# Rescheduled steady-state step: interleaving of lookups, row sums, pair products and activations across the tensor, vector and scalar engines

A Trainium2 kernel in raw Bass, reviewed for correctness before it was run.

## The reference

~~~python
import numpy as np
import jax
import jax.numpy as jnp
def _softmax(x, axis=-1):
    return jax.nn.softmax(x, axis=axis)
def _gelu(x):
    return jax.nn.gelu(x, approximate=True)
def _silu(x):
    return jax.nn.silu(x)
def _sigmoid(x):
    return jax.nn.sigmoid(x)
def _layernorm(x, axis=-1, eps=1e-05):
    m = jnp.mean(x, axis=axis, keepdims=True)
    v = jnp.var(x, axis=axis, keepdims=True)
    return (x - m) / jnp.sqrt(v + eps)
def _scatter_add(tgt, idx, src, axis=0):
    return tgt.at[idx].add(src)
def _segment_sum(src, seg, n):
    return jax.ops.segment_sum(src, seg, n)
kernel_name = 'mk_dlrm_tower_d1_rec_r8_83852e'
def setup_inputs(seed: int=0):
    np.random.seed(seed)
    _w = jnp.asarray
    def _rec_inputs():
        import jax
        import jax.numpy as jnp
        _tk = jax.random.key(seed)
        dense_ctx = jax.random.normal(jax.random.fold_in(_tk, 190), (2048, 16), jnp.float32)
        ids = jnp.stack([jax.random.randint(jax.random.fold_in(_tk, 200 + f), (2048,), 0, v, jnp.int32) for f, v in enumerate([125000, 1000, 1250, 1000, 125000, 125000, 1250, 12500, 12500, 12500, 1000, 1250, 1000, 12500, 12500, 1250, 1000, 12500, 1250, 1000, 1000, 1000, 1250, 1000, 1000, 12500, 1250, 1000, 1000, 1000, 1000, 1000, 1000, 1000, 1250, 12500, 1000, 1000, 1000])], axis=1)
        tbl_0 = 0.05 * jax.random.normal(jax.random.fold_in(_tk, 500 + 0), (125000, 64), jnp.float32)
        tbl_1 = 0.05 * jax.random.normal(jax.random.fold_in(_tk, 500 + 1), (1000, 64), jnp.float32)
        tbl_2 = 0.05 * jax.random.normal(jax.random.fold_in(_tk, 500 + 2), (1250, 64), jnp.float32)
        tbl_3 = 0.05 * jax.random.normal(jax.random.fold_in(_tk, 500 + 3), (1000, 64), jnp.float32)
        tbl_4 = 0.05 * jax.random.normal(jax.random.fold_in(_tk, 500 + 4), (125000, 64), jnp.float32)
        tbl_5 = 0.05 * jax.random.normal(jax.random.fold_in(_tk, 500 + 5), (125000, 64), jnp.float32)
        tbl_6 = 0.05 * jax.random.normal(jax.random.fold_in(_tk, 500 + 6), (1250, 64), jnp.float32)
        tbl_7 = 0.05 * jax.random.normal(jax.random.fold_in(_tk, 500 + 7), (12500, 64), jnp.float32)
        tbl_8 = 0.05 * jax.random.normal(jax.random.fold_in(_tk, 500 + 8), (12500, 64), jnp.float32)
        tbl_9 = 0.05 * jax.random.normal(jax.random.fold_in(_tk, 500 + 9), (12500, 64), jnp.float32)
        tbl_10 = 0.05 * jax.random.normal(jax.random.fold_in(_tk, 500 + 10), (1000, 64), jnp.float32)
        tbl_11 = 0.05 * jax.random.normal(jax.random.fold_in(_tk, 500 + 11), (1250, 64), jnp.float32)
        tbl_12 = 0.05 * jax.random.normal(jax.random.fold_in(_tk, 500 + 12), (1000, 64), jnp.float32)
        tbl_13 = 0.05 * jax.random.normal(jax.random.fold_in(_tk, 500 + 13), (12500, 64), jnp.float32)
        tbl_14 = 0.05 * jax.random.normal(jax.random.fold_in(_tk, 500 + 14), (12500, 64), jnp.float32)
        tbl_15 = 0.05 * jax.random.normal(jax.random.fold_in(_tk, 500 + 15), (1250, 64), jnp.float32)
        tbl_16 = 0.05 * jax.random.normal(jax.random.fold_in(_tk, 500 + 16), (1000, 64), jnp.float32)
        tbl_17 = 0.05 * jax.random.normal(jax.random.fold_in(_tk, 500 + 17), (12500, 64), jnp.float32)
        tbl_18 = 0.05 * jax.random.normal(jax.random.fold_in(_tk, 500 + 18), (1250, 64), jnp.float32)
        tbl_19 = 0.05 * jax.random.normal(jax.random.fold_in(_tk, 500 + 19), (1000, 64), jnp.float32)
        tbl_20 = 0.05 * jax.random.normal(jax.random.fold_in(_tk, 500 + 20), (1000, 64), jnp.float32)
        tbl_21 = 0.05 * jax.random.normal(jax.random.fold_in(_tk, 500 + 21), (1000, 64), jnp.float32)
        tbl_22 = 0.05 * jax.random.normal(jax.random.fold_in(_tk, 500 + 22), (1250, 64), jnp.float32)
        tbl_23 = 0.05 * jax.random.normal(jax.random.fold_in(_tk, 500 + 23), (1000, 64), jnp.float32)
        tbl_24 = 0.05 * jax.random.normal(jax.random.fold_in(_tk, 500 + 24), (1000, 64), jnp.float32)
        tbl_25 = 0.05 * jax.random.normal(jax.random.fold_in(_tk, 500 + 25), (12500, 64), jnp.float32)
        tbl_26 = 0.05 * jax.random.normal(jax.random.fold_in(_tk, 500 + 26), (1250, 64), jnp.float32)
        tbl_27 = 0.05 * jax.random.normal(jax.random.fold_in(_tk, 500 + 27), (1000, 64), jnp.float32)
        tbl_28 = 0.05 * jax.random.normal(jax.random.fold_in(_tk, 500 + 28), (1000, 64), jnp.float32)
        tbl_29 = 0.05 * jax.random.normal(jax.random.fold_in(_tk, 500 + 29), (1000, 64), jnp.float32)
        tbl_30 = 0.05 * jax.random.normal(jax.random.fold_in(_tk, 500 + 30), (1000, 64), jnp.float32)
        tbl_31 = 0.05 * jax.random.normal(jax.random.fold_in(_tk, 500 + 31), (1000, 64), jnp.float32)
        tbl_32 = 0.05 * jax.random.normal(jax.random.fold_in(_tk, 500 + 32), (1000, 64), jnp.float32)
        tbl_33 = 0.05 * jax.random.normal(jax.random.fold_in(_tk, 500 + 33), (1000, 64), jnp.float32)
        tbl_34 = 0.05 * jax.random.normal(jax.random.fold_in(_tk, 500 + 34), (1250, 64), jnp.float32)
        tbl_35 = 0.05 * jax.random.normal(jax.random.fold_in(_tk, 500 + 35), (12500, 64), jnp.float32)
        tbl_36 = 0.05 * jax.random.normal(jax.random.fold_in(_tk, 500 + 36), (1000, 64), jnp.float32)
        tbl_37 = 0.05 * jax.random.normal(jax.random.fold_in(_tk, 500 + 37), (1000, 64), jnp.float32)
        tbl_38 = 0.05 * jax.random.normal(jax.random.fold_in(_tk, 500 + 38), (1000, 64), jnp.float32)
        _rk = jax.random.fold_in(_tk, 7)
        W_top1 = 0.0363456 * jax.random.normal(jax.random.fold_in(_tk, 801), (757, 512), jnp.float32)
        W_top2 = 0.0441942 * jax.random.normal(jax.random.fold_in(_tk, 802), (512, 256), jnp.float32)
        W_top3 = 0.0625 * jax.random.normal(jax.random.fold_in(_tk, 803), (256, 1), jnp.float32)
        b_top1 = jnp.zeros((512,), jnp.float32)
        b_top2 = jnp.zeros((256,), jnp.float32)
        return (dense_ctx, ids, tbl_0, tbl_1, tbl_2, tbl_3, tbl_4, tbl_5, tbl_6, tbl_7, tbl_8, tbl_9, tbl_10, tbl_11, tbl_12, tbl_13, tbl_14, tbl_15, tbl_16, tbl_17, tbl_18, tbl_19, tbl_20, tbl_21, tbl_22, tbl_23, tbl_24, tbl_25, tbl_26, tbl_27, tbl_28, tbl_29, tbl_30, tbl_31, tbl_32, tbl_33, tbl_34, tbl_35, tbl_36, tbl_37, tbl_38, W_top1, b_top1, W_top2, b_top2, W_top3)
    dense_ctx, ids, tbl_0, tbl_1, tbl_2, tbl_3, tbl_4, tbl_5, tbl_6, tbl_7, tbl_8, tbl_9, tbl_10, tbl_11, tbl_12, tbl_13, tbl_14, tbl_15, tbl_16, tbl_17, tbl_18, tbl_19, tbl_20, tbl_21, tbl_22, tbl_23, tbl_24, tbl_25, tbl_26, tbl_27, tbl_28, tbl_29, tbl_30, tbl_31, tbl_32, tbl_33, tbl_34, tbl_35, tbl_36, tbl_37, tbl_38, W_top1, b_top1, W_top2, b_top2, W_top3 = _rec_inputs()
    def _L0_rec_setup():
        import jax, jax.numpy as jnp
        import numpy as np
        NUM_FIELDS = 39
        _ROW, _COL = np.triu_indices(NUM_FIELDS, k=1)
        key = jax.random.key(seed)
        x = jax.random.normal(key, (2048, NUM_FIELDS, 64), dtype=jnp.float32)
        return {'x': x}
    _L0_rec_all = _L0_rec_setup()
    _L0_rec_in = {k: v for k, v in _L0_rec_all.items() if k in ()}
    del _L0_rec_all
    return {'dense_ctx': dense_ctx, 'ids': ids, 'tbl_0': tbl_0, 'tbl_1': tbl_1, 'tbl_2': tbl_2, 'tbl_3': tbl_3, 'tbl_4': tbl_4, 'tbl_5': tbl_5, 'tbl_6': tbl_6, 'tbl_7': tbl_7, 'tbl_8': tbl_8, 'tbl_9': tbl_9, 'tbl_10': tbl_10, 'tbl_11': tbl_11, 'tbl_12': tbl_12, 'tbl_13': tbl_13, 'tbl_14': tbl_14, 'tbl_15': tbl_15, 'tbl_16': tbl_16, 'tbl_17': tbl_17, 'tbl_18': tbl_18, 'tbl_19': tbl_19, 'tbl_20': tbl_20, 'tbl_21': tbl_21, 'tbl_22': tbl_22, 'tbl_23': tbl_23, 'tbl_24': tbl_24, 'tbl_25': tbl_25, 'tbl_26': tbl_26, 'tbl_27': tbl_27, 'tbl_28': tbl_28, 'tbl_29': tbl_29, 'tbl_30': tbl_30, 'tbl_31': tbl_31, 'tbl_32': tbl_32, 'tbl_33': tbl_33, 'tbl_34': tbl_34, 'tbl_35': tbl_35, 'tbl_36': tbl_36, 'tbl_37': tbl_37, 'tbl_38': tbl_38, 'W_top1': W_top1, 'b_top1': b_top1, 'W_top2': W_top2, 'b_top2': b_top2, 'W_top3': W_top3}
def reference(dense_ctx, ids, tbl_0, tbl_1, tbl_2, tbl_3, tbl_4, tbl_5, tbl_6, tbl_7, tbl_8, tbl_9, tbl_10, tbl_11, tbl_12, tbl_13, tbl_14, tbl_15, tbl_16, tbl_17, tbl_18, tbl_19, tbl_20, tbl_21, tbl_22, tbl_23, tbl_24, tbl_25, tbl_26, tbl_27, tbl_28, tbl_29, tbl_30, tbl_31, tbl_32, tbl_33, tbl_34, tbl_35, tbl_36, tbl_37, tbl_38, W_top1, b_top1, W_top2, b_top2, W_top3):
    import jax
    import jax.numpy as jnp
    def _L0_rec_ref(x):
        import jax, jax.numpy as jnp
        import numpy as np
        NUM_FIELDS = 39
        _ROW, _COL = np.triu_indices(NUM_FIELDS, k=1)
        s = jnp.sum(x, axis=-1)
        return s[:, _ROW] * s[:, _COL]
    e = jnp.stack([tbl_0[ids[:, 0]], tbl_1[ids[:, 1]], tbl_2[ids[:, 2]], tbl_3[ids[:, 3]], tbl_4[ids[:, 4]], tbl_5[ids[:, 5]], tbl_6[ids[:, 6]], tbl_7[ids[:, 7]], tbl_8[ids[:, 8]], tbl_9[ids[:, 9]], tbl_10[ids[:, 10]], tbl_11[ids[:, 11]], tbl_12[ids[:, 12]], tbl_13[ids[:, 13]], tbl_14[ids[:, 14]], tbl_15[ids[:, 15]], tbl_16[ids[:, 16]], tbl_17[ids[:, 17]], tbl_18[ids[:, 18]], tbl_19[ids[:, 19]], tbl_20[ids[:, 20]], tbl_21[ids[:, 21]], tbl_22[ids[:, 22]], tbl_23[ids[:, 23]], tbl_24[ids[:, 24]], tbl_25[ids[:, 25]], tbl_26[ids[:, 26]], tbl_27[ids[:, 27]], tbl_28[ids[:, 28]], tbl_29[ids[:, 29]], tbl_30[ids[:, 30]], tbl_31[ids[:, 31]], tbl_32[ids[:, 32]], tbl_33[ids[:, 33]], tbl_34[ids[:, 34]], tbl_35[ids[:, 35]], tbl_36[ids[:, 36]], tbl_37[ids[:, 37]], tbl_38[ids[:, 38]]], axis=1)
    z = _L0_rec_ref(e)
    z = z.reshape(z.shape[0], -1)
    h = jnp.concatenate([z, dense_ctx], axis=1)
    h = jnp.maximum(h @ W_top1 + b_top1, 0.0)
    h = jnp.maximum(h @ W_top2 + b_top2, 0.0)
    y = h @ W_top3
    return y
_drawn_inputs = setup_inputs
def setup_inputs(seed=0):
    import zlib
    import numpy as np
    out = dict(_drawn_inputs(seed))
    spreads = {'b_top1': (0.0, 0.1), 'b_top2': (0.0, 0.1)}
    factors = {}
    for name, (base, spread) in spreads.items():
        noise = np.random.default_rng([zlib.crc32(name.encode()), seed]).standard_normal(out[name].shape)
        drawn = base * np.exp(spread * noise) if base else spread * noise
        out[name] = jnp.asarray(drawn.astype(out[name].dtype))
    for name, factor in factors.items():
        out[name] = (out[name] * factor).astype(out[name].dtype)
    return out
~~~

## The kernel before

This version passed the check below.

~~~python
from contextlib import ExitStack
import concourse.bass as bass
from concourse import mybir
ALU = mybir.AluOpType
ACT = mybir.ActivationFunctionType
AX = mybir.AxisListType
F32 = mybir.dt.float32
BF16 = mybir.dt.bfloat16
F32R = mybir.dt.float32r
I32 = mybir.dt.int32
FIRST = 0
P = 128
BATCH = 2048
CHUNK = 512
CHUNKS = BATCH // CHUNK
TILES = CHUNK // P
DIM = 64
FIELDS = 39
DENSE = 16
VOCAB = [125000, 1000, 1250, 1000, 125000, 125000, 1250, 12500, 12500, 12500, 1000, 1250, 1000, 12500, 12500,
         1250, 1000, 12500, 1250, 1000, 1000, 1000, 1250, 1000, 1000, 12500, 1250, 1000, 1000, 1000, 1000,
         1000, 1000, 1000, 1250, 12500, 1000, 1000, 1000]
SHELVES = 125
SPLIT = 112
W8, W10, WMID = 8, 10, 100
F8 = [f for f in range(FIELDS) if VOCAB[f] == SHELVES * W8]
F10 = [f for f in range(FIELDS) if VOCAB[f] == SHELVES * W10]
EARLY = F8 + F10
LARGE = [f for f in range(FIELDS) if VOCAB[f] > SHELVES * WMID]
MIDDLE = [f for f in range(FIELDS) if VOCAB[f] == SHELVES * WMID]
NMID = 3
LATE = LARGE + MIDDLE
ORDER = EARLY + LATE
NE, NL = len(EARLY), len(LATE)
NFETCH = NL - NMID
NHOT = NE + NMID
LANE = 32
PER_GROUP = P // LANE
GROUPS = NE // PER_GROUP
GROUP_W = [W8 if ORDER[g * PER_GROUP] in F8 else W10 for g in range(GROUPS)]
G8 = GROUP_W.count(W8)
BATCHES = [(0, 3), (3, G8), (G8, GROUPS)]
PARTS = 3
RE, RL = PARTS * NE, PARTS * NL
PIECE = 25
PIECES = WMID // PIECE
STAGES = 4
PAIRS = FIELDS * (FIELDS - 1) // 2
EARLY_PAIRS = NE * (NE - 1) // 2
KCH = 6
KROWS = [P, P, EARLY_PAIRS - 2 * P, P, P, PAIRS - EARLY_PAIRS + DENSE - 2 * P]
H1, H2 = 512, 256
M1, M2 = H1 // P, H2 // P
ROUND = 12582912.0
QR_ROWS = CHUNKS * NHOT
C_PART, C_J8, C_J10, C_INV, C_OFF, C_NEGW = range(6)
O_SUM = 0
O_E1 = O_SUM + GROUPS * RE
O_E2 = O_E1 + KCH * P
O_L1 = O_E2 + 3 * P
O_L2 = O_L1 + P
O_ID = O_L2 + 3 * P
O_SLOT = O_ID + P
NCONST = O_SLOT + WMID
MID_STEPS = [1, 3, 5, 7]
GROUP_STEPS = [8, 9, 10, 12, 13, 14, 16]
SUM_STEPS = GROUP_STEPS[1:] + [17]
ROW_STEPS = [0, 2, 4]
PIECE_STEP = 17
ZRING = 3
def build_tower(nc, ids_rows, ids_cols, dense_t, tab8, tab10, late_tables, w1, w2, columns, fconst, bconst, out):
    assert EARLY_PAIRS <= 3 * P and sum(KROWS) == w1.shape[0] and QR_ROWS <= P
    with ExitStack() as ctx:
        def sb(name, shape, dt):
            return ctx.enter_context(nc.sbuf_tensor(name, shape, dt))
        def ps(name):
            return ctx.enter_context(nc.psum_tensor(name, [P, CHUNK], F32))
        def sem(name):
            return ctx.enter_context(nc.semaphore(name))
        shelf_dram = nc.dram_tensor("shelf_scratch", (CHUNKS, NHOT, CHUNK), BF16, kind="Internal").ap()
        slot_dram = nc.dram_tensor("slot_scratch", (CHUNKS, NHOT, CHUNK), BF16, kind="Internal").ap()
        fc = sb("fc", [P, 6], F32)
        bc = sb("bc", [P, NCONST], BF16)
        shelf_h = sb("shelf_h", [QR_ROWS, CHUNK], BF16)
        slot_h = sb("slot_h", [QR_ROWS, CHUNK], BF16)
        idc = sb("idc", [P, CHUNKS * TILES * NL], I32)
        idx = sb("idx", [P, TILES, NL], I32)
        mid_shelf = sb("mid_shelf", [P, CHUNKS * TILES, NMID], F32)
        mid_slot = sb("mid_slot", [P, CHUNKS * TILES * NMID], F32)
        stage = sb("stage", [P, STAGES, PER_GROUP * W10 * DIM], F32)
        tsum = sb("tsum", [P, NE, W10], F32)
        trest = sb("trest", [P, NE, W10], F32)
        tparts = sb("tparts", [P, NE, LANE], BF16)
        msum = sb("msum", [P, NMID, WMID], F32)
        mrest = sb("mrest", [P, NMID, WMID], F32)
        mparts = sb("mparts", [P, NMID, PARTS, WMID], BF16)
        shelf_b = sb("shelf_b", [P, NHOT, CHUNK], BF16)
        slot_b = sb("slot_b", [P, GROUPS, CHUNK], BF16)
        onehot = sb("onehot", [P, NHOT, CHUNK], BF16)
        picked = sb("picked", [P, GROUPS, CHUNK], BF16)
        mid_picked = sb("mid_picked", [P, NMID, WMID], F32)
        rows = sb("rows", [P, TILES, NL, DIM], F32)
        rsum = sb("rsum", [P, TILES, NL], F32)
        rrest = sb("rrest", [P, 2, TILES, NL], F32)
        rparts = sb("rparts", [P, TILES, PARTS, NL], BF16)
        s_early = sb("s_early", [RE, CHUNK], BF16)
        s_late = sb("s_late", [RL, CHUNK], BF16)
        factor = sb("factor", [P, CHUNK], F32)
        z = sb("z", [P, CHUNK], F32)
        idr = factor[0:QR_ROWS, :].bitcast(I32)
        shelf_f = z[0:QR_ROWS, :]
        z_hi = sb("z_hi", [P, ZRING, CHUNK], F32R)
        z_lo = sb("z_lo", [P, ZRING, CHUNK], F32R)
        dense = sb("dense", [DENSE, CHUNK], F32)
        w1_hi = sb("w1_hi", [P, KCH, H1], F32R)
        w1_lo = sb("w1_lo", [P, KCH, H1], F32R)
        w2_sb = sb("w2_sb", [P, M1, H2], F32)
        cols = sb("cols", [P, 2 * M2 + M1], F32)
        w3_sb, b1_sb, b2_sb = cols[:, 0:M2], cols[:, M2:M2 + M1], cols[:, M2 + M1:]
        hidden = sb("hidden", [P, M1 + M2, CHUNK], F32)
        w1_raw = hidden
        h1, h2 = hidden[:, 0:M1, :], hidden[:, M1:, :]
        y_sb = sb("y_sb", [1, CHUNK], F32)
        look = ps("look")
        early = ps("early")
        pa = ps("pa")
        pb = ps("pb")
        ph = [ps(f"ph{m}") for m in range(M1)]
        FIRST_BANKS = [look, ph[3]]
        SPREAD_BANKS = ph[0:3]
        sum_w = bc[:, O_SUM:O_E1].rearrange("p (g s) -> p g s", g=GROUPS)
        ident = bc[:, O_ID:O_ID + P]
        slots = bc[:, O_SLOT:NCONST]
        ids_in = sem("ids_in")
        consts_in = sem("consts_in")
        bconst_in = sem("bconst_in")
        idc_in = sem("idc_in")
        dense_in = sem("dense_in")
        w1_in = sem("w1_in")
        w2_in = sem("w2_in")
        w1_rounded = sem("w1_rounded")
        w1_split = sem("w1_split")
        stage_in = [sem(f"stage_in{i}") for i in range(STAGES)]
        stage_summed = sem("stage_summed")
        shelf_calc = sem("shelf_calc")
        shelf_spread = sem("shelf_spread")
        shelf_copied = sem("shelf_copied")
        shelf_ready = sem("shelf_ready")
        slot_ready = sem("slot_ready")
        mid_calc = sem("mid_calc")
        scratch_shelf = sem("scratch_shelf")
        scratch_slot = sem("scratch_slot")
        shelf_in = [sem(f"shelf_in{g}") for g in range(GROUPS + 1)]
        slot_in = [sem(f"slot_in{n}") for n in range(PER_GROUP)]
        zeroed = sem("zeroed")
        table_split = sem("table_split")
        tparts_ready = sem("tparts_ready")
        mid_split = sem("mid_split")
        mparts_ready = sem("mparts_ready")
        onehot_ready = sem("onehot_ready")
        mid_onehot_ready = sem("mid_onehot_ready")
        looked_up = sem("looked_up")
        picked_ready = sem("picked_ready")
        mid_looked_up = sem("mid_looked_up")
        mid_ready = sem("mid_ready")
        idx_ready = sem("idx_ready")
        rows_in = [sem(f"rows_in{t}") for t in range(TILES)]
        rows_summed = [sem(f"rows_summed{t}") for t in range(TILES)]
        row_split = sem("row_split")
        rparts_ready = sem("rparts_ready")
        early_acc = sem("early_acc")
        early_ready = sem("early_ready")
        late_acc = sem("late_acc")
        late_ready = sem("late_ready")
        selected = sem("selected")
        factor_ready = sem("factor_ready")
        z_product = sem("z_product")
        dense_placed = sem("dense_placed")
        z_hi_ready = sem("z_hi_ready")
        z_lo_ready = sem("z_lo_ready")
        h1_acc = sem("h1_acc")
        h1_ready = sem("h1_ready")
        h2_acc = sem("h2_acc")
        h2_ready = sem("h2_ready")
        y_acc = sem("y_acc")
        y_ready = sem("y_ready")
        y_out = sem("y_out")
        block = ctx.enter_context(nc.Block())
        @block.sync
        def _(sp):
            sp.dma_start(idr[:, :], ids_rows).then_inc(ids_in, 16)
            sp.dma_start(fc[:, :], fconst).then_inc(consts_in, 16)
            def to_stage(use, n, src):
                if use >= STAGES:
                    sp.wait_ge(stage_summed, use - STAGES + 1)
                for a, b in ((0, SPLIT), (SPLIT, SHELVES)):
                    sp.dma_start(stage[a:b, use % STAGES, 0:n], src[a:b, :]).then_inc(stage_in[use % STAGES], 16)
            def load_group(g):
                n = PER_GROUP * GROUP_W[g] * DIM
                to_stage(g, n, tab8[:, g * n:(g + 1) * n] if g < G8 else tab10[:, (g - G8) * n:(g - G8 + 1) * n])
            def load_shelves(c, first, last):
                for g in range(first, last):
                    a, b = g * PER_GROUP, min((g + 1) * PER_GROUP, NHOT)
                    sp.dma_start(shelf_b[:, a:b, :],
                                 shelf_dram[bass.ds(c, 1), a:b, :].rearrange("c f n -> c (f n)").partition_broadcast(P)
                                 ).then_inc(shelf_in[g], 16)
            def load_slots(c):
                for lane in range(PER_GROUP):
                    sp.dma_start(slot_b[lane * LANE:(lane + 1) * LANE, :, :],
                                 slot_dram[bass.ds(c, 1), 0:NE, :].rearrange("c (g l) n -> l c g n", l=PER_GROUP)[lane]
                                 .partition_broadcast(LANE)).then_inc(slot_in[lane], 16)
            load_group(0)
            load_group(1)
            sp.wait_ge(slot_ready, 1)
            sp.dma_start(slot_dram.rearrange("c f n -> (c f) n"), slot_h[:, :]).then_inc(scratch_slot, 16)
            load_group(2)
            load_group(3)
            sp.dma_start(shelf_dram.rearrange("c f n -> (c f) n"), shelf_h[:, :]).then_inc(scratch_shelf, 16)
            sp.wait_ge(scratch_slot, 16)
            load_slots(0)
            for g in range(STAGES, GROUPS):
                load_group(g)
            a = 0
            for k in range(KCH):
                for r0, r1 in ((0, SPLIT), (SPLIT, KROWS[k])):
                    sp.dma_start(w1_raw[r0:r1, k, :], w1[a + r0:a + r1, :]).then_inc(w1_in, 16)
                a += KROWS[k]
            sp.dma_start(w2_sb[:, :, :], w2.rearrange("(k p) n -> p k n", p=P)).then_inc(w2_in, 16)
            sp.wait_ge(scratch_shelf, 16)
            sp.wait_ge(onehot_ready, GROUPS)
            load_shelves(1, 0, GROUPS + 1)
            for i in range(NMID):
                for q in range(PIECES):
                    src = late_tables[NFETCH + i].rearrange("(q r) d -> q (r d)", q=SHELVES)
                    to_stage(GROUPS + i * PIECES + q, PIECE * DIM, src[:, q * PIECE * DIM:(q + 1) * PIECE * DIM])
                if i == 0:
                    sp.wait_ge(picked_ready, GROUPS)
                    load_slots(1)
            with sp.Fori(2, CHUNKS) as c:
                sp.wait_ge(onehot_ready, c * GROUPS)
                load_shelves(c, 0, GROUPS)
                sp.wait_ge(mid_onehot_ready, c - 1)
                load_shelves(c, GROUPS, GROUPS + 1)
                sp.wait_ge(picked_ready, c * GROUPS)
                load_slots(c)
        @block.gpsimd
        def _(pool):
            pool.dma_start(idc[:, :], ids_cols).then_inc(idc_in, 16)
            pool.wait_ge(idc_in, 16)
            def fetch(c, t, fields):
                pool.tensor_copy(idx[:, t, 0:fields], idc[:, bass.ds((c * TILES + t) * NL, fields)]
                                 ).then_inc(idx_ready, 1)
                pool.wait_ge(idx_ready, c * TILES + t + 1)
                pool.nop(nofuse=True)
                for k in range(fields):
                    pool.indirect_dma_start(rows[:, t, k, :], None, late_tables[k],
                                            bass.IndirectOffsetOnAxis(ap=idx[:, t, k:k + 1], axis=0)
                                            ).then_inc(rows_in[t], 16)
            for t in range(TILES):
                fetch(0, t, NL)
            with pool.Fori(1, CHUNKS) as c:
                for t in range(TILES):
                    pool.wait_ge(rows_summed[t], c)
                    fetch(c, t, NFETCH)
        def rows_landed(c, first):
            return 16 * NL if first else 16 * NL + 16 * NFETCH * c
        @block.vector
        def _(dve):
            dve.wait_ge(ids_in, 16)
            dve.wait_ge(consts_in, 16)
            dve.tensor_scalar(shelf_f[:, :], idr[:, :], fc[0:QR_ROWS, C_INV:C_INV + 1],
                              fc[0:QR_ROWS, C_OFF:C_OFF + 1], ALU.mult, ALU.add).then_inc(shelf_calc, 1)
            dve.wait_ge(shelf_calc, 1)
            dve.tensor_scalar(shelf_h[:, :], shelf_f[:, :], ROUND, ROUND, ALU.add,
                              ALU.subtract).then_inc(shelf_ready, 1)
            dve.wait_ge(shelf_ready, 1)
            dve.scalar_tensor_tensor(out=slot_h[:, :], in0=shelf_h[:, :], scalar=fc[0:QR_ROWS, C_NEGW:C_NEGW + 1],
                                     in1=idr[:, :], op0=ALU.mult, op1=ALU.add).then_inc(slot_ready, 1)
            dve.memset(tparts[:, :, :], 0.0).then_inc(zeroed, 1)
            dve.wait_ge(idc_in, 16)
            mid_ids = idc[:, :].rearrange("p (t k) -> p t k", k=NL)[:, :, NFETCH:NL]
            dve.tensor_scalar(mid_shelf[:, :, :], mid_ids, 1.0 / WMID, 0.5 / WMID - 0.5, ALU.mult,
                              ALU.add).then_inc(mid_calc, 1)
            dve.wait_ge(mid_calc, 1)
            dve.tensor_scalar(mid_shelf[:, :, :], mid_shelf[:, :, :], ROUND, ROUND, ALU.add,
                              ALU.subtract).then_inc(mid_calc, 1)
            dve.wait_ge(mid_calc, 2)
            dve.scalar_tensor_tensor(out=mid_slot[:, :].rearrange("p (t k) -> p t k", k=NMID),
                                     in0=mid_shelf[:, :, :], scalar=-float(WMID), in1=mid_ids, op0=ALU.mult,
                                     op1=ALU.add).then_inc(mid_calc, 1)
            def split(value, rest, part, calc, base, done):
                dve.tensor_copy(part(0), value).then_inc(calc, 1)
                dve.wait_ge(calc, base + 1)
                dve.tensor_tensor(rest(0), value, part(0), ALU.subtract).then_inc(calc, 1)
                dve.wait_ge(calc, base + 2)
                dve.tensor_copy(part(1), rest(0)).then_inc(calc, 1)
                dve.wait_ge(calc, base + 3)
                dve.tensor_tensor(rest(1), rest(0), part(1), ALU.subtract).then_inc(calc, 1)
                dve.wait_ge(calc, base + 4)
                dve.tensor_copy(part(2), rest(1)).then_inc(done, 1)
            def sum_stage(use, n, o):
                dve.wait_ge(stage_in[use % STAGES], 32 * (use // STAGES + 1))
                dve.tensor_reduce(o, stage[0:SHELVES, use % STAGES, 0:n * DIM].rearrange("p (r d) -> p r d", d=DIM),
                                  AX.X, ALU.add).then_inc(stage_summed, 1)
            def onehots(c, g):
                a, b = g * PER_GROUP, min((g + 1) * PER_GROUP, NHOT)
                if c is FIRST:
                    dve.wait_ge(shelf_copied, b)
                else:
                    dve.wait_ge(shelf_in[g], 16 * c)
                dve.tensor_scalar(onehot[0:SHELVES, a:b, :], shelf_b[0:SHELVES, a:b, :],
                                  fc[0:SHELVES, C_PART:C_PART + 1], None, ALU.is_equal
                                  ).then_inc(onehot_ready if g < GROUPS else mid_onehot_ready, 1)
            def pick(c, g, bank):
                if g == 0:
                    for lane in range(PER_GROUP):
                        dve.wait_ge(slot_in[lane], 16 * (c + 1))
                dve.wait_ge(looked_up, c * GROUPS + g + 1)
                j = C_J8 if GROUP_W[g] == W8 else C_J10
                dve.scalar_tensor_tensor(out=picked[:, g, :], in0=slot_b[:, g, :], scalar=fc[:, j:j + 1],
                                         in1=bank[:, :], op0=ALU.is_equal, op1=ALU.mult).then_inc(picked_ready, 1)
            def pick_middle(c, t):
                dve.wait_ge(mid_looked_up, (c - 1) * TILES + t + 1)
                if t == 0:
                    dve.wait_ge(mid_calc, 3)
                else:
                    dve.wait_ge(mid_ready, ((c - 1) * TILES + t) * NMID)
                for i in range(NMID):
                    dve.scalar_tensor_tensor(out=mid_picked[:, i, :], in0=slots,
                                             scalar=mid_slot[:, bass.ds((c * TILES + t) * NMID + i, 1)],
                                             in1=look[:, i * WMID:(i + 1) * WMID], op0=ALU.is_equal, op1=ALU.mult,
                                             accum_out=rsum[:, t, NFETCH + i:NFETCH + i + 1]
                                             ).then_inc(mid_ready, 1)
            def sum_rows(c, t, first):
                n = NL if first else NFETCH
                dve.wait_ge(rows_in[t], rows_landed(c, first))
                dve.tensor_reduce(rsum[:, t, 0:n], rows[:, t, 0:n, :], AX.X, ALU.add).then_inc(rows_summed[t], 1)
            def split_rows(c, first):
                for t in range(TILES):
                    dve.wait_ge(rows_summed[t], c + 1)
                if not first:
                    dve.wait_ge(mid_ready, c * TILES * NMID)
                split(rsum[:, :, :], lambda i: rrest[:, i, :, :], lambda i: rparts[:, :, i, :], row_split, 4 * c,
                      rparts_ready)
            def multiply(c, k):
                if not (k == 0 and c is FIRST):
                    dve.wait_ge(z_lo_ready, c * KCH + k)
                dve.wait_ge(factor_ready, c * KCH + k + 1)
                dve.tensor_tensor(z[0:KROWS[k], :], factor[0:KROWS[k], :], pb[0:KROWS[k], :],
                                  ALU.mult).then_inc(z_product, 1)
            def remainder(c, k):
                dve.wait_ge(z_hi_ready, c * KCH + k + 1)
                dve.tensor_tensor(z_lo[0:KROWS[k], k % ZRING, :], z[0:KROWS[k], :],
                                  z_hi[0:KROWS[k], k % ZRING, :].bitcast(F32), ALU.subtract).then_inc(z_lo_ready, 1)
            for n, (a, b) in enumerate(BATCHES):
                w = GROUP_W[a]
                for g in range(a, b):
                    sum_stage(g, PER_GROUP * w, tsum[0:SHELVES, g * PER_GROUP:(g + 1) * PER_GROUP, 0:w])
                dve.wait_ge(stage_summed, b)
                if n == 0:
                    dve.wait_ge(zeroed, 1)
                fa, fb = a * PER_GROUP, b * PER_GROUP
                split(tsum[0:SHELVES, fa:fb, 0:w], lambda i: (trest, tsum)[i][0:SHELVES, fa:fb, 0:w],
                      lambda i: tparts[0:SHELVES, fa:fb, i * w:(i + 1) * w], table_split, 4 * n, tparts_ready)
                for g in range(a, b):
                    onehots(FIRST, g)
                if n > 0:
                    for g in range(*BATCHES[n - 1]):
                        pick(0, g, FIRST_BANKS[g % 2])
            for g in range(*BATCHES[-1]):
                pick(0, g, FIRST_BANKS[g % 2])
            multiply(FIRST, 0)
            for k in range(KCH):
                dve.wait_ge(w1_rounded, k + 1)
                dve.tensor_tensor(w1_lo[0:KROWS[k], k, :], w1_raw[0:KROWS[k], k, :],
                                  w1_hi[0:KROWS[k], k, :].bitcast(F32), ALU.subtract).then_inc(w1_split, 1)
                if k == 1:
                    remainder(0, 0)
                    multiply(0, 1)
            def sum_middle(n):
                i, q = divmod(n, PIECES)
                sum_stage(GROUPS + n, PIECE, msum[0:SHELVES, i, q * PIECE:(q + 1) * PIECE])
                if q == PIECES - 1:
                    dve.wait_ge(stage_summed, GROUPS + n + 1)
                    split(msum[0:SHELVES, i, :], lambda n: (mrest, msum)[n][0:SHELVES, i, :],
                          lambda n: mparts[0:SHELVES, i, n, :], mid_split, 4 * i, mparts_ready)
            def step(c, first=False, last=False):
                for k in range(KCH):
                    for m in range(M1):
                        at = k * M1 + m
                        if not last:
                            if at == 4:
                                onehots(c + 1, 0)
                            if at in GROUP_STEPS:
                                g = GROUP_STEPS.index(at)
                                if g + 1 < GROUPS:
                                    onehots(c + 1, g + 1)
                                pick(c + 1, g, look)
                            if at == 11:
                                onehots(c + 1, GROUPS)
                        if m == 0 and not (last and k == KCH - 1):
                            remainder(c + (k + 1) // KCH, (k + 1) % KCH)
                        if at in ROW_STEPS:
                            sum_rows(c, ROW_STEPS.index(at), first)
                        if at in MID_STEPS and not first:
                            pick_middle(c, MID_STEPS.index(at))
                        if first and at >= PIECE_STEP:
                            sum_middle(at - PIECE_STEP)
                    if k == 1:
                        sum_rows(c, TILES - 1, first)
                        split_rows(c, first)
                    if not (last and k >= KCH - 2):
                        multiply(c + (k + 2) // KCH, (k + 2) % KCH)
                if first:
                    for n in range(KCH * M1 - PIECE_STEP, NMID * PIECES):
                        sum_middle(n)
            step(0, first=True)
            with dve.Fori(1, CHUNKS - 1) as c:
                step(c)
            step(CHUNKS - 1, last=True)
        @block.scalar
        def _(act):
            act.dma_start(bc[:, :], bconst).then_inc(bconst_in, 16)
            act.dma_start(dense[:, :], dense_t[:, 0:CHUNK]).then_inc(dense_in, 16)
            act.dma_start(cols[:, :], columns).then_inc(w2_in, 16)
            for f in range(NE):
                act.wait_ge(shelf_spread, f + 1)
                act.copy(shelf_b[:, f, :], SPREAD_BANKS[f % 3][:, :]).then_inc(shelf_copied, 1)
            act.wait_ge(w1_in, 16 * 2 * KCH)
            for k in range(KCH):
                act.copy(w1_hi[0:KROWS[k], k, :], w1_raw[0:KROWS[k], k, :]).then_inc(w1_rounded, 1)
            def round_z(c, k, last=False):
                act.wait_ge(selected, c * KCH + k + 1)
                act.copy(factor[0:KROWS[k], :], pa[0:KROWS[k], :]).then_inc(factor_ready, 1)
                act.wait_ge(z_product, c * KCH + k + 1)
                if k == KCH - 1:
                    act.wait_ge(dense_in, 16 * (c + 1))
                    act.copy(z[0:DENSE, :], dense[:, :]).then_inc(dense_placed, 1)
                    act.wait_ge(dense_placed, c + 1)
                    if not last:
                        act.dma_start(dense[:, :], dense_t[:, bass.ds((c + 1) * CHUNK, CHUNK)]).then_inc(dense_in, 16)
                act.copy(z_hi[0:KROWS[k], k % ZRING, :], z[0:KROWS[k], :]).then_inc(z_hi_ready, 1)
            act.wait_ge(early_acc, 1)
            act.copy(s_early[:, :], early[0:RE, :]).then_inc(early_ready, 1)
            act.wait_ge(w2_in, 32)
            round_z(0, 0)
            round_z(0, 1)
            def step(c, last=False):
                for k in range(KCH):
                    if k == 1:
                        act.wait_ge(late_acc, c + 1)
                        act.copy(s_late[:, :], look[0:RL, :]).then_inc(late_ready, 1)
                    if k == 4 and not last:
                        act.wait_ge(early_acc, c + 2)
                        act.copy(s_early[:, :], early[0:RE, :]).then_inc(early_ready, 1)
                    if not (last and k >= KCH - 2):
                        round_z(c + (k + 2) // KCH, (k + 2) % KCH, last)
                for m in range(M1):
                    act.wait_ge(h1_acc, c * M1 + m + 1)
                    act.activation(h1[:, m, :], ph[m][:, :], ACT.Relu, bias=b1_sb[:, m:m + 1]).then_inc(h1_ready, 1)
                for m in range(M2):
                    act.wait_ge(h2_acc, c * M2 + m + 1)
                    act.activation(h2[:, m, :], ph[m][:, :], ACT.Relu, bias=b2_sb[:, m:m + 1]).then_inc(h2_ready, 1)
                act.wait_ge(y_acc, c + 1)
                act.copy(y_sb[:, :], ph[2][0:1, :]).then_inc(y_ready, 1)
                act.wait_ge(y_ready, c + 1)
                act.dma_start(out[:, bass.ds(c * CHUNK, CHUNK)], y_sb[:, :]).then_inc(y_out, 16)
            step(0)
            with act.Fori(1, CHUNKS - 1) as c:
                act.wait_ge(y_out, 16 * c)
                step(c)
            act.wait_ge(y_out, 16 * (CHUNKS - 1))
            step(CHUNKS - 1, last=True)
            act.wait_ge(y_out, 16 * CHUNKS)
        @block.tensor
        def _(pe):
            pe.wait_ge(bconst_in, 16)
            def lookup(c, g, bank):
                pe.wait_ge(onehot_ready, c * GROUPS + g + 1)
                for lane in range(PER_GROUP):
                    f = g * PER_GROUP + lane
                    mm = pe.matmul(bank[lane * LANE:(lane + 1) * LANE, :], tparts[0:SHELVES, f, :],
                                   onehot[0:SHELVES, f, :], start=True, stop=True)
                mm.then_inc(looked_up, 1)
            def sum_lanes(c, g):
                pe.wait_ge(picked_ready, c * GROUPS + g + 1)
                mm = pe.matmul(early[0:RE, :], sum_w[:, g, :], picked[:, g, :], start=(g == 0),
                               stop=(g == GROUPS - 1))
                if g == GROUPS - 1:
                    mm.then_inc(early_acc, 1)
            def lookup_middle(c, t):
                if t == 0:
                    pe.wait_ge(mid_onehot_ready, c)
                    pe.wait_ge(mparts_ready, NMID)
                else:
                    pe.wait_ge(mid_ready, ((c - 1) * TILES + t) * NMID)
                for i in range(NMID):
                    for part in range(PARTS):
                        mm = pe.matmul(look[:, i * WMID:(i + 1) * WMID], onehot[0:SHELVES, NE + i, t * P:(t + 1) * P],
                                       mparts[0:SHELVES, i, part, :], start=(part == 0), stop=(part == PARTS - 1))
                mm.then_inc(mid_looked_up, 1)
            def transpose_late(c, first):
                pe.wait_ge(rparts_ready, c + 1)
                if not first:
                    pe.wait_ge(mid_ready, c * TILES * NMID)
                for t in range(TILES):
                    mm = pe.matmul(look[0:RL, t * P:(t + 1) * P], rparts[:, t, :, :].rearrange("p a f -> p (a f)"),
                                   ident, start=True, stop=True)
                mm.then_inc(late_acc, 1)
            def select(c, k):
                n = KROWS[k]
                def pick_rows(bank, o_early=None, o_late=None):
                    if o_early is not None:
                        mm = pe.matmul(bank[0:n, :], bc[0:RE, o_early:o_early + n], s_early[:, :],
                                       start=True, stop=o_late is None)
                    if o_late is not None:
                        mm = pe.matmul(bank[0:n, :], bc[0:RL, o_late:o_late + n], s_late[:, :],
                                       start=o_early is None, stop=True)
                    return mm
                if k == 0:
                    pe.wait_ge(early_ready, c + 1)
                if k == 3:
                    pe.wait_ge(late_ready, c + 1)
                if not (k == 0 and c is FIRST):
                    pe.wait_ge(z_product, c * KCH + k)
                pick_rows(pa, O_E1 + k * P, O_L1 if k == 5 else None)
                if k < 3:
                    pick_rows(pb, O_E2 + k * P).then_inc(selected, 1)
                else:
                    pick_rows(pb, None, O_L2 + (k - 3) * P).then_inc(selected, 1)
            pe.wait_ge(shelf_ready, 1)
            for f in range(NE):
                if f >= 3:
                    pe.wait_ge(shelf_copied, f - 2)
                pe.matmul(SPREAD_BANKS[f % 3][:, :], ident[0:QR_ROWS, f:f + 1].to_broadcast([QR_ROWS, P]),
                          shelf_h[:, :], start=True, stop=True).then_inc(shelf_spread, 1)
            for a, b in BATCHES:
                for g in range(a, b):
                    pe.wait_ge(tparts_ready, BATCHES.index((a, b)) + 1)
                    if g >= 2:
                        pe.wait_ge(picked_ready, g - 1)
                    lookup(0, g, FIRST_BANKS[g % 2])
                    if g > 0:
                        sum_lanes(0, g - 1)
            sum_lanes(0, GROUPS - 1)
            select(FIRST, 0)
            select(0, 1)
            pe.wait_ge(w2_in, 32)
            pe.wait_ge(w1_split, KCH)
            def step(c, first=False, last=False):
                for k in range(KCH):
                    pe.wait_ge(z_lo_ready, c * KCH + k + 1)
                    n = KROWS[k]
                    for m in range(M1):
                        if k == 0 and m == 2 and not first:
                            pe.wait_ge(y_ready, c)
                        hi, lo = w1_hi[0:n, k, m * P:(m + 1) * P], w1_lo[0:n, k, m * P:(m + 1) * P]
                        pe.matmul(ph[m][:, :], hi, z_hi[0:n, k % ZRING, :], start=(k == 0), stop=False)
                        pe.matmul(ph[m][:, :], hi, z_lo[0:n, k % ZRING, :], start=False, stop=False)
                        mm = pe.matmul(ph[m][:, :], lo, z_hi[0:n, k % ZRING, :], start=False, stop=(k == KCH - 1))
                        if k == KCH - 1:
                            mm.then_inc(h1_acc, 1)
                        at = k * M1 + m
                        if not last and at in GROUP_STEPS:
                            g = GROUP_STEPS.index(at)
                            if g > 0:
                                pe.wait_ge(picked_ready, (c + 1) * GROUPS + g)
                            lookup(c + 1, g, look)
                        if not last and at in SUM_STEPS:
                            sum_lanes(c + 1, SUM_STEPS.index(at))
                        if not first and at in MID_STEPS:
                            lookup_middle(c, MID_STEPS.index(at))
                    if k == 1:
                        transpose_late(c, first)
                    if not (last and k >= KCH - 2):
                        select(c + (k + 2) // KCH, (k + 2) % KCH)
                for k in range(M1):
                    pe.wait_ge(h1_ready, c * M1 + max(k + 1, M2))
                    for m in range(M2):
                        mm = pe.matmul(ph[m][:, :], w2_sb[:, k, m * P:(m + 1) * P], h1[:, k, :],
                                       start=(k == 0), stop=(k == M1 - 1))
                        if k == M1 - 1:
                            mm.then_inc(h2_acc, 1)
                for m in range(M2):
                    pe.wait_ge(h2_ready, c * M2 + m + 1)
                    mm = pe.matmul(ph[2][0:1, :], w3_sb[:, m:m + 1], h2[:, m, :], start=(m == 0),
                                   stop=(m == M2 - 1))
                mm.then_inc(y_acc, 1)
            step(0, first=True)
            with pe.Fori(1, CHUNKS - 1) as c:
                step(c)
            step(CHUNKS - 1, last=True)
def _pairs():
    early = [(a, b) for a in range(NE) for b in range(a + 1, NE)]
    late = [(a, b) for a in range(NE) for b in range(NE, FIELDS)]
    late += [(a, b) for a in range(NE, FIELDS) for b in range(a + 1, FIELDS)]
    late[2 * P:2 * P] = [None] * DENSE
    return [early[0:P], early[P:2 * P], early[2 * P:], late[0:P], late[P:2 * P], late[2 * P:]]
def _w1_rows(np):
    index = {pair: n for n, pair in enumerate(zip(*(x.tolist() for x in np.triu_indices(FIELDS, k=1))))}
    rows, dense = [], PAIRS
    for chunk in _pairs():
        for pair in chunk:
            if pair is None:
                rows.append(dense)
                dense += 1
            else:
                rows.append(index[tuple(sorted((ORDER[pair[0]], ORDER[pair[1]])))])
    return np.array(rows)
def _shape_constants(np):
    fconst = np.zeros((P, 6), np.float32)
    p = np.arange(P)
    fconst[:, C_PART] = p
    for col, w in ((C_J8, W8), (C_J10, W10)):
        r = p % LANE
        fconst[:, col] = np.where(r < PARTS * w, r % w, -1)
    for row in range(QR_ROWS):
        f = row % NHOT
        w = VOCAB[ORDER[f]] // SHELVES if f < NE else WMID
        fconst[row, C_INV] = 1.0 / w
        fconst[row, C_OFF] = 0.5 / w - 0.5
        fconst[row, C_NEGW] = -w
    bconst = np.zeros((P, NCONST), np.float32)
    for g in range(GROUPS):
        w = GROUP_W[g]
        for lane in range(PER_GROUP):
            for i in range(PARTS):
                a = lane * LANE + i * w
                bconst[a:a + w, O_SUM + g * RE + i * NE + g * PER_GROUP + lane] = 1
    for k, chunk in enumerate(_pairs()):
        for r, pair in enumerate(chunk):
            for place, o_early, o_late in zip(pair or (), (O_E1 + k * P, O_E2 + k * P), (O_L1, O_L2 + (k - 3) * P)):
                for i in range(PARTS):
                    if place < NE:
                        bconst[i * NE + place, o_early + r] = 1
                    else:
                        bconst[i * NL + place - NE, o_late + r] = 1
    bconst[p, O_ID + p] = 1
    bconst[:, O_SLOT:] = np.arange(WMID)
    return fconst, bconst
def kernel(**inputs):
    import numpy as np
    import concourse.bacc as bacc
    from concourse.bass_utils import run_bass_kernel_spmd
    nc = bacc.Bacc("TRN2", target_bir_lowering=False, num_devices=1)
    arrays = {}
    def dram(name, a):
        a = np.ascontiguousarray(a)
        arrays[name] = a
        return nc.dram_tensor(name, a.shape, mybir.dt.from_np(a.dtype), kind="ExternalInput").ap()
    ids = np.asarray(inputs["ids"])
    hot = np.array(EARLY + LATE[NFETCH:])
    by_field = ids.T[hot].reshape(NHOT, CHUNKS, CHUNK).transpose(1, 0, 2).reshape(QR_ROWS, CHUNK)
    by_row = ids[:, np.array(LATE)].reshape(BATCH // P, P, NL).transpose(1, 0, 2).reshape(P, -1)
    def shelves(fields):
        return np.concatenate([np.asarray(inputs[f"tbl_{f}"]).reshape(SHELVES, -1) for f in fields], axis=1)
    columns = np.concatenate([np.asarray(inputs[n]).reshape(-1, P).T for n in ("W_top3", "b_top1", "b_top2")], axis=1)
    fconst, bconst = _shape_constants(np)
    out = nc.dram_tensor("out", (1, BATCH), F32, kind="ExternalOutput").ap()
    build_tower(
        nc, dram("ids_rows", by_field), dram("ids_cols", by_row), dram("dense_t", np.asarray(inputs["dense_ctx"]).T),
        dram("tab8", shelves(F8)), dram("tab10", shelves(F10)), [dram(f"tab_{f}", inputs[f"tbl_{f}"]) for f in LATE],
        dram("w1", np.asarray(inputs["W_top1"])[_w1_rows(np)]), dram("w2", inputs["W_top2"]),
        dram("columns", columns), dram("fconst", fconst), dram("bconst", bconst.astype(np.dtype("bfloat16"))), out)
    r = run_bass_kernel_spmd(nc, [arrays], core_ids=[0])
    return r.results[0]["out"].reshape(BATCH, 1)
~~~

## The change

The change tightens the per-chunk step. The middle-table lookups move to the first four slots, the row sums follow them, and the next chunk's seven group lookups run back to back in slots 8 to 14. Pair chunk 3 is selected and multiplied one slot into `k == 2`, so the tensor engine does not stall on the late sums right after the transpose. On the scalar engine, `s_early` is refreshed inside the last rounding of a chunk. The second rounding of the next chunk moves behind the h1 activations, still ahead of the second-layer activations, and the output-buffer wait moves to just before `y_sb` is written.

~~~diff
--- before.py
+++ after.py
@@ -61,12 +61,12 @@
 O_L2 = O_L1 + P
 O_ID = O_L2 + 3 * P
 O_SLOT = O_ID + P
 NCONST = O_SLOT + WMID
-MID_STEPS = [1, 3, 5, 7]
-GROUP_STEPS = [8, 9, 10, 12, 13, 14, 16]
-SUM_STEPS = GROUP_STEPS[1:] + [17]
-ROW_STEPS = [0, 2, 4]
+MID_STEPS = [0, 1, 2, 3]
+GROUP_STEPS = [8, 9, 10, 11, 12, 13, 14]
+SUM_STEPS = GROUP_STEPS[1:] + [15]
+ROW_STEPS = [4, 5, 6]
 PIECE_STEP = 17
 ZRING = 3
 def build_tower(nc, ids_rows, ids_cols, dense_t, tab8, tab10, late_tables, w1, w2, columns, fconst, bconst, out):
     assert EARLY_PAIRS <= 3 * P and sum(KROWS) == w1.shape[0] and QR_ROWS <= P
@@ -395,11 +395,13 @@
                                 g = GROUP_STEPS.index(at)
                                 if g + 1 < GROUPS:
                                     onehots(c + 1, g + 1)
                                 pick(c + 1, g, look)
-                            if at == 11:
+                            if at == 7:
                                 onehots(c + 1, GROUPS)
-                        if m == 0 and not (last and k == KCH - 1):
+                        if at == 8:
+                            multiply(c, 3)
+                        if m == (k == 2) and not (last and k == KCH - 1):
                             remainder(c + (k + 1) // KCH, (k + 1) % KCH)
                         if at in ROW_STEPS:
                             sum_rows(c, ROW_STEPS.index(at), first)
                         if at in MID_STEPS and not first:
@@ -408,9 +410,9 @@
                             sum_middle(at - PIECE_STEP)
                     if k == 1:
                         sum_rows(c, TILES - 1, first)
                         split_rows(c, first)
-                    if not (last and k >= KCH - 2):
+                    if k != 1 and not (last and k >= KCH - 2):
                         multiply(c + (k + 2) // KCH, (k + 2) % KCH)
                 if first:
                     for n in range(KCH * M1 - PIECE_STEP, NMID * PIECES):
                         sum_middle(n)
@@ -431,8 +433,11 @@
                 act.copy(w1_hi[0:KROWS[k], k, :], w1_raw[0:KROWS[k], k, :]).then_inc(w1_rounded, 1)
             def round_z(c, k, last=False):
                 act.wait_ge(selected, c * KCH + k + 1)
                 act.copy(factor[0:KROWS[k], :], pa[0:KROWS[k], :]).then_inc(factor_ready, 1)
+                if k == KCH - 1 and not last:
+                    act.wait_ge(early_acc, c + 2)
+                    act.copy(s_early[:, :], early[0:RE, :]).then_inc(early_ready, 1)
                 act.wait_ge(z_product, c * KCH + k + 1)
                 if k == KCH - 1:
                     act.wait_ge(dense_in, 16 * (c + 1))
                     act.copy(z[0:DENSE, :], dense[:, :]).then_inc(dense_placed, 1)
@@ -444,33 +449,34 @@
             act.copy(s_early[:, :], early[0:RE, :]).then_inc(early_ready, 1)
             act.wait_ge(w2_in, 32)
             round_z(0, 0)
             round_z(0, 1)
-            def step(c, last=False):
+            def step(c, first=False, last=False):
                 for k in range(KCH):
                     if k == 1:
                         act.wait_ge(late_acc, c + 1)
                         act.copy(s_late[:, :], look[0:RL, :]).then_inc(late_ready, 1)
+                    if k < 4:
+                        round_z(c, k + 2, last)
                     if k == 4 and not last:
-                        act.wait_ge(early_acc, c + 2)
-                        act.copy(s_early[:, :], early[0:RE, :]).then_inc(early_ready, 1)
-                    if not (last and k >= KCH - 2):
-                        round_z(c + (k + 2) // KCH, (k + 2) % KCH, last)
+                        round_z(c + 1, 0)
                 for m in range(M1):
                     act.wait_ge(h1_acc, c * M1 + m + 1)
                     act.activation(h1[:, m, :], ph[m][:, :], ACT.Relu, bias=b1_sb[:, m:m + 1]).then_inc(h1_ready, 1)
+                if not last:
+                    round_z(c + 1, 1)
                 for m in range(M2):
                     act.wait_ge(h2_acc, c * M2 + m + 1)
                     act.activation(h2[:, m, :], ph[m][:, :], ACT.Relu, bias=b2_sb[:, m:m + 1]).then_inc(h2_ready, 1)
                 act.wait_ge(y_acc, c + 1)
+                if not first:
+                    act.wait_ge(y_out, 16 * c)
                 act.copy(y_sb[:, :], ph[2][0:1, :]).then_inc(y_ready, 1)
                 act.wait_ge(y_ready, c + 1)
                 act.dma_start(out[:, bass.ds(c * CHUNK, CHUNK)], y_sb[:, :]).then_inc(y_out, 16)
-            step(0)
+            step(0, first=True)
             with act.Fori(1, CHUNKS - 1) as c:
-                act.wait_ge(y_out, 16 * c)
                 step(c)
-            act.wait_ge(y_out, 16 * (CHUNKS - 1))
             step(CHUNKS - 1, last=True)
             act.wait_ge(y_out, 16 * CHUNKS)
         @block.tensor
         def _(pe):
@@ -564,16 +570,20 @@
                         if not last and at in GROUP_STEPS:
                             g = GROUP_STEPS.index(at)
                             if g > 0:
                                 pe.wait_ge(picked_ready, (c + 1) * GROUPS + g)
+                            else:
+                                pe.wait_ge(late_ready, c + 1)
                             lookup(c + 1, g, look)
                         if not last and at in SUM_STEPS:
                             sum_lanes(c + 1, SUM_STEPS.index(at))
                         if not first and at in MID_STEPS:
                             lookup_middle(c, MID_STEPS.index(at))
+                        if at == 8:
+                            select(c, 3)
                     if k == 1:
                         transpose_late(c, first)
-                    if not (last and k >= KCH - 2):
+                    elif not (last and k >= KCH - 2):
                         select(c + (k + 2) // KCH, (k + 2) % KCH)
                 for k in range(M1):
                     pe.wait_ge(h1_ready, c * M1 + max(k + 1, M2))
                     for m in range(M2):
~~~

## The check

The check is the build for the chip, then a run in the instruction-level simulator with its race detector on. The run must end, and the outputs must be finite and agree with the reference within bounds. The ways it can end:

A. it passes
B. a data race: two accesses to the same memory (SBUF, PSUM or DRAM) that nothing orders, a PSUM bank conflict among them
C. a semaphore race: a wait that different increments can meet, or an increment or clear that is not ordered with a wait and can change what the wait sees
D. deadlock or hang: instructions wait on each other for ever, whether the build finds the cycle, the simulator stops, or the run times out
E. NaN or inf turns up in an output or on the way
F. wrong values: finite, but they differ from the reference by more than the check allows
G. a read of memory that was never written or still holds another tile's data, or an access out of bounds
H. the build refuses the kernel: no space, an operand or instruction that the hardware rules do not allow, or a check of the builder such as low-precision accumulation
I. the chip stops the program with an error

## The review, before the run

The constants are NE=28, NL=11, GROUPS=7, KCH=6, M1=4, with `at` running 0..23. The trace covers first, looped and last steps.

**Bank `look` (riskiest).** It is written by `lookup_middle` (slots 0-3), `transpose_late` (end of k=1) and `lookup(c+1, g)` (slots 8-14). The vector engine and the `s_late` copy read it.
- `select(c, 3)` used to wait on `late_ready` before slot 8; it now comes after `lookup(c+1, 0)`. The new `pe.wait_ge(late_ready, c + 1)` in the g=0 branch restores that order.
- For g>0, `picked_ready >= (c+1)*7+g` covers the previous pick.
- `lookup_middle(c, 0)` follows `sum_lanes(c, 6)` at slot 15 of the step before, which waited `picked_ready >= c*7+7`.
- `transpose_late` waits `mid_ready >= c*12`. Closed.

**`s_early` and bank `early`.** Every `select(c, k)` reads `s_early` through `O_E1`, k=5 included. The moved copy in `round_z(c, 5)` sits behind `selected >= c*6+6`, so all six selects have finished. `early_acc >= c+2` comes from slot 15, before `select(c, 5)` in tensor order, so the wait cannot block. `sum_lanes(c+1, 0)` follows `select(c, 0)`, which waited `early_ready >= c+1`. `early_ready` gets one increment in the prologue and one in each step but the last.

**`z`, `factor`, `pa`, `pb`.**
- `m == (k == 2)` puts `remainder(c, 3)` at slot 9 and the others at m=0.
- The vector order is remainder 1, multiply 2, remainder 2, multiply 3 (slot 8), remainder 3 (slot 9), multiply 4, and so on. It strictly alternates, and each multiply waits `z_lo_ready`.
- `select(c, k)` waits `z_product >= c*6+k`, protecting `pa`, `pb` and `factor`.
- Selects, multiplies and roundings share the order 2,3,4,5,0',1'. The last step stops all three at 5.

**`z_hi`/`z_lo` ring of 3.** `select(c, 3)` at slot 8 reuses ring slot 0, whose k=0 matmuls ended at slot 3. `select(c+1, 1)` reuses ring slot 1 after k=4. Both writes follow `selected`. Safe.

**Middle one-hots.** `onehots(c + 1, GROUPS)` moves to slot 7. `pick_middle(c, 3)` at slot 3 already waited `mid_looked_up >= (c-1)*4+4`, so the old planes have been read. The shelf reload waits `mid_onehot_ready >= c-1` and still matches.

**`rsum`, `rparts`.** `pick_middle` writes columns 8-10 and later `sum_rows` writes 0-7. The previous `split_rows` waited past both reads of `rsum`. Rewriting `rparts` follows a `looked_up` wait later than the old transpose.

**Deadlock.**
- Slot 8: the tensor engine needs `late_ready`. That needs `split_rows`, which needs slots 0-7 on the vector engine and `round_z(c, 2)`, all earlier.
- `multiply(c, 3)` follows `pick(c+1, 0)`, whose lookup precedes `select(c, 3)`. `remainder(c, 3)` needs only that product.
- Tensor slot 10 needs `pick(c+1, 1)`, which precedes `remainder(c, 3)`.
- `round_z(c+1, 1)` after the four h1 activations needs `select(c+1, 1)`, issued before the second-layer matmuls. Its product follows `remainder(c+1, 0)`, fed by `round_z(c+1, 0)` before h1.
- In step 0, `pick(1, 0)` is still at slot 8. `load_slots(1)` needs only the seven table stages already summed. No cycle.

**Output.** `y_out >= 16*c` now precedes the `y_sb` write. Only one output DMA is in flight, and the final wait is 64. `y_ready >= c` still guards `ph[2]`; h1 and h2 waits guard the other `ph` banks.

**Numerics, shapes, initialisation.** Operands, accumulation starts and arithmetic are unchanged. `SUM_STEPS` is [9..15], seven entries matching the seven groups.

The place deserving least trust is slot 8, where the `look` hand-off, group lookup and moved select meet; the direct `late_ready` wait closes it.

Chances: A 92%, B 3%, C 1%, D 2%, E 0.3%, F 0.8%, G 0.4%, H 0.4%, I 0.1%.

Forecast: A

## The result

The version passed the check.

## An earlier try

An earlier version of this change failed with a data race:

~~~text
PsumBankConflict: PSUM bank conflict (core 0): Activation READ(look) and the earlier PE WRITE(look) both use PSUM bank 0, partitions 0-31, and nothing orders them: the earlier instruction is PE instruction #101 and engine Activation is only synchronized with PE instructions through #97. Two engines may not access one 2048-byte PSUM bank within the same 32-partition quadrant at the same time, reads included and whether or not their bytes overlap (here partitions 0-31 on PE and 0-32 on Activation): the bank is one single-ported RAM per partition and the hardware does not arbitrate. On trn2 the NEFF runs to completion and NRT reports TRAINIUM_NC_ERROR_TYPE_PSUM_COLLISION (NRT_EXEC_COMPLETED_WITH_ERR, code 1004), a colliding read can return corrupted data and a colliding Activation or DVE write is mostly dropped; measured for every pairing of a PE write, an Activation read or write and a DVE read or write in one block, clean across quadrants and across banks. Order the two with a semaphore wait, or put them on different banks. (neuron-cc's scheduler fences such pairs, in a pass concourse does not run; Tile serializes the accesses to each PSUM bank.)
[cut]
~~~

From that version to this one:

~~~diff
--- before.py
+++ after.py
@@ -571,6 +571,8 @@
                             g = GROUP_STEPS.index(at)
                             if g > 0:
                                 pe.wait_ge(picked_ready, (c + 1) * GROUPS + g)
+                            else:
+                                pe.wait_ge(late_ready, c + 1)
                             lookup(c + 1, g, look)
                         if not last and at in SUM_STEPS:
                             sum_lanes(c + 1, SUM_STEPS.index(at))
~~~

## Which parts matter

Each of these was run through the same check:

- the change without its part at lines 453 to 461 (from `if k == 4 and not last:`) of the kernel before: failed with a data race ("RaceCondition: Single-core race (core 0) / WRITE(s_early) without proper synchronization with prior op READ(s_early) which is PE instruction #177, but this WRITE is only synchronized with PE instructions through #163. / Prior Instruction I-1631 :  PE Matmult out=[dt.float32@pb_set:[[512, 128], [1, 512]]] in=[dt.bfloat16@s_early_set:[[512, 84], [1, 512]], dt.bfloat16@bc_set+1356:[[2480, 84], [1, 128]]] start_tensor_calc=True stop_tensor_calc=True tile_size=(128, 128) tile_position=(0, 0)  update:S[selected]++1")
- the change without its part at lines 465 to 472 (from `act.copy(y_sb[:, :], ph[2][0:1, :]).then_inc(y_ready, 1)`) of the kernel before: passed the check

## Why

The change holds because each moved instruction either keeps an old ordering edge or gets a new one in its place.

**Bank `look` at slot 8.** `transpose_late` writes the late sums there at the end of `k == 1`. The scalar engine reads them with `act.copy(s_late[:, :], look[0:RL, :])`, and slot 8 then overwrites the bank with `lookup(c + 1, 0, look)`.

In the kernel before, `select(c, 3)` ran straight after the transpose. Its `if k == 3: pe.wait_ge(late_ready, c + 1)` therefore also kept the lookup behind the copy. The change moves that select behind the lookup, so the edge is lost unless it is written again.

The earlier try did not write it again and failed with `PsumBankConflict`. Counting matmuls from 1, in tensor order:
- 28 spreads, 28 lookups and 7 lane sums make 63. Two selects of two bring it to 67.
- Slots 0 to 3 end at 79, `select(0, 2)` at 81, slots 4 to 7 at 93.
- The four transposes end at 97. Slot 8 adds 98 to 100, and lane 0 of `lookup(1, 0)` is 101.

This matches the report: the scalar engine was ordered only through #97, by `late_acc`, and #101 wrote partitions 0-31 while the copy reads `RL` = 33 rows. The only difference from that try to this version is `else: pe.wait_ge(late_ready, c + 1)`, so that line decides.

**`s_early`.** The refresh now sits in `round_z(c, 5)`, behind `act.wait_ge(selected, c * KCH + k + 1)`. All six selects of the chunk have then read the old values. The old copy at `k == 4` had to go with the move.

The run that left out the part at lines 453 to 461 raced on `s_early`. The report fits a second copy still standing at `k == 4`. Continuing the count with `select(0, 3)` at 105 and 106, `select(0, 5)` ends at 163. The twelve matmuls of `k == 4` end at 175, and `select(1, 0)` is 176 and 177.

The reported offset 1356 is `O_E2`, so #177 is the `pb` matmul of `select(1, 0)`. The first copy's `early_ready` had released it, and the second copy was ordered only through `selected` at #163.

**The wait inside `round_z`.** `act.wait_ge(early_acc, c + 2)` stands before the `z_hi` copy, so `k == KCH - 1` matters. On the vector engine `pick(c + 1, 6)` at slot 14 comes before `multiply(c, 5)` and `remainder(c, 5)`. On the tensor engine `sum_lanes(c + 1, 6)` at slot 15 comes before `select(c, 5)`.

Had the copy been placed in round 4, the vector engine's `remainder(c, 4)` at slot 12 would stand before `pick(c + 1, 6)` at slot 14. The scalar engine would wait for `early_acc`, which needs that pick. The vector engine would wait at slot 12 for the `z_hi_ready` that the scalar engine raises only afterwards. That is a cycle (not run).

**Product chain.** Select, multiply and round all keep the order 2, 3, 4, 5, then 0 and 1 of the next chunk. `multiply` waits on `z_lo_ready`, and `select` waits on `z_product`, so `z`, `factor`, `pa` and `pb` are each taken over in turn.

**Output wait.** The run with the `y_out` wait back in its old place (lines 465 to 472) also passed. Both placements order the output DMA before the next `y_sb` write.

**Not settled.** `MID_STEPS`, `ROW_STEPS`, the mid one-hots at slot 7 and `m == (k == 2)` were not run apart. Beyond the passing run of the whole change, their safety rests on reading the waits. Whether the new order is faster is not shown.

## On a chip

The PSUM — Partial Sum Buffer page of the Trainium skill says two engines on one bank and quadrant at once raise a collision error on trn2, and the new `late_ready` wait is what keeps slot 8 clear of that. No chip run is shown, so any speed gained by the reordering and the float32r results on silicon rest on nothing shown.

## The review in hindsight

The forecast of A was right. The deciding step was to ask what `select(c, 3)` had been ordering besides its own operands: "`select(c, 3)` used to wait on `late_ready` before slot 8; it now comes after `lookup(c+1, 0)`." The review then tied the new wait in the g=0 branch to that lost edge. The earlier try shows that this place fails without the line, and the review also named slot 8 as deserving the least trust.

On `s_early` it checked both sides, the reads through `selected` and the count: "`early_ready` gets one increment in the prologue and one in each step but the last." The run with lines 453 to 461 left out fits exactly a breach of that count, a second copy in each step but the last.

One small inaccuracy: "`load_slots(1)` needs only the seven table stages already summed." The queue also passes `sp.wait_ge(onehot_ready, GROUPS)` and `sp.wait_ge(picked_ready, GROUPS)` before it. Both are met before step 0 on the vector engine, so the conclusion stands.

## What to carry to other kernels

When an instruction moves later in one engine's stream, list every buffer and bank its waits were protecting for the instructions it moves behind, and write those waits again where they are now first needed. A wait placed for one operand may be the only thing keeping another engine's read of a PSUM bank clear of the next write. When a buffer refresh is moved, check that one copy and one increment remain for each value the reader waits for, because with two copies the first one's increment releases the reader before the second one writes.
